# Re-slotting the shared FFN's down products across the block schedule, with a matching tweak to the tail filler count

A Trainium2 kernel in raw Bass, reviewed for correctness before it was run.

## The reference

~~~python
import numpy as np
import jax
import jax.numpy as jnp
def _softmax(x, axis=-1):
    return jax.nn.softmax(x, axis=axis)
def _gelu(x):
    return jax.nn.gelu(x, approximate=True)
def _silu(x):
    return jax.nn.silu(x)
def _sigmoid(x):
    return jax.nn.sigmoid(x)
def _layernorm(x, axis=-1, eps=1e-05):
    m = jnp.mean(x, axis=axis, keepdims=True)
    v = jnp.var(x, axis=axis, keepdims=True)
    return (x - m) / jnp.sqrt(v + eps)
def _scatter_add(tgt, idx, src, axis=0):
    return tgt.at[idx].add(src)
def _segment_sum(src, seg, n):
    return jax.ops.segment_sum(src, seg, n)
kernel_name = 'mk_xattn_ffn_d1_seqx_r4_82780e'
def setup_inputs(seed: int=0):
    np.random.seed(seed)
    _w = jnp.asarray
    def _rec_inputs():
        import jax
        import jax.numpy as jnp
        _rk = jax.random.key(seed)
        x = -0.0005207 + 1.001 * jax.random.normal(jax.random.fold_in(_rk, 1), (4, 1024, 256), jnp.float32)
        _lenS = 1024 - jax.random.randint(jax.random.fold_in(_rk, 7), (4,), 0, max(1, 1024 // 4) + 1, jnp.int32)
        _lenS2 = 77 - jax.random.randint(jax.random.fold_in(_rk, 8), (4,), 0, max(1, 77 // 4) + 1, jnp.int32)
        _ctx_1024P = jax.random.normal(jax.random.fold_in(_rk, 12), (4, 16, 256), jnp.float32)
        _ctx_1024c = jax.random.dirichlet(jax.random.fold_in(_rk, 512), 0.3 * jnp.ones((16,), jnp.float32), (4, 77))
        _ctx_1024t = jnp.einsum('bsk,bkd->bsd', _ctx_1024c, _ctx_1024P)
        _ctx_1024t = _ctx_1024t * jax.lax.rsqrt(jnp.mean(jnp.square(_ctx_1024t)) + 1e-12) * 0.953939
        ctx_1024 = 0.00191187 + 0.999416 * (_ctx_1024t + 0.3 * jax.random.normal(jax.random.fold_in(_rk, 612), (4, 77, 256), jnp.float32))
        _validS = jnp.arange(1024)[None, :] < _lenS[:, None]
        _validS2 = jnp.arange(77)[None, :] < _lenS2[:, None]
        _causal = jnp.tril(jnp.ones((1024, 1024), dtype=bool))
        mask_BxS_ff1 = jnp.where(jnp.ones((4, 1024), dtype=bool), 1.0, 0.0).astype(jnp.float32)
        mask_BxS2_ik0 = jnp.where(jnp.broadcast_to(_validS2[:, :], (4, 77)), 0, 1).astype(jnp.int32)
        return (x, ctx_1024, mask_BxS_ff1, mask_BxS2_ik0)
    x, ctx_1024, mask_BxS_ff1, mask_BxS2_ik0 = _rec_inputs()
    def _L0_xattn_setup():
        import jax, jax.numpy as jnp
        import numpy as np
        B, F, T, D = (8, 64, 32, 256)
        NEG = -1e+30
        key = jax.random.key(seed)
        ks = jax.random.split(key, 10)
        s = 1.0 / np.sqrt(D)
        return {'features': jax.random.normal(ks[0], (B, F, D), jnp.float32), 'masks': jnp.ones((B, F), jnp.float32), 'textual_features': jax.random.normal(ks[1], (B, T, D), jnp.float32), 'q_masks': jax.random.randint(ks[2], (B, T), 0, 2, jnp.int32), 'Ws': jax.random.normal(ks[3], (D, D), jnp.float32) * s, 'W': jax.random.normal(ks[4], (D, D), jnp.float32) * s, 'w': jax.random.normal(ks[5], (D, 1), jnp.float32) * s, 'b': jax.random.normal(ks[6], (1, D), jnp.float32) * s, 'Wcw': jax.random.normal(ks[7], (1, D), jnp.float32) * s, 'bcw': jnp.zeros((1,), jnp.float32), 'Wcb': jax.random.normal(ks[8], (1, D), jnp.float32) * s, 'bcb': jnp.zeros((1,), jnp.float32)}
    _L0_xattn_all = _L0_xattn_setup()
    _L0_xattn_in = {k: v for k, v in _L0_xattn_all.items() if k in ('Ws', 'W', 'w', 'b', 'Wcw', 'bcw', 'Wcb', 'bcb')}
    del _L0_xattn_all
    def _L0_ffn_setup():
        import jax, jax.numpy as jnp
        import numpy as np
        NUM_EXPERTS = 8
        CAP_FACTOR = 1.0
        MIN_CAP = 8
        key = jax.random.key(seed)
        ks = jax.random.split(key, 10)
        G, S, D, H, E = (4, 1024, 256, 1024, NUM_EXPERTS)
        s = 0.02
        return {'x': jax.random.normal(ks[0], (G, S, D), dtype=jnp.float32), 'gate': jax.random.normal(ks[1], (D, E), dtype=jnp.float32) * s, 'W1': jax.random.normal(ks[2], (E, D, H), dtype=jnp.float32) * s, 'b1': jnp.zeros((E, H), dtype=jnp.float32), 'W2': jax.random.normal(ks[3], (E, H, D), dtype=jnp.float32) * s, 'b2': jnp.zeros((E, D), dtype=jnp.float32), 'Ws1': jax.random.normal(ks[4], (D, H), dtype=jnp.float32) * s, 'bs1': jnp.zeros((H,), dtype=jnp.float32), 'Ws2': jax.random.normal(ks[5], (H, D), dtype=jnp.float32) * s, 'bs2': jnp.zeros((D,), dtype=jnp.float32)}
    _L0_ffn_all = _L0_ffn_setup()
    _L0_ffn_in = {k: v for k, v in _L0_ffn_all.items() if k in ('gate', 'W1', 'b1', 'W2', 'b2', 'Ws1', 'bs1', 'Ws2', 'bs2')}
    del _L0_ffn_all
    return {'x': x, 'ctx_1024': ctx_1024, 'mask_BxS_ff1': mask_BxS_ff1, 'mask_BxS2_ik0': mask_BxS2_ik0, 'L0_xattn_Ws': _L0_xattn_in['Ws'], 'L0_xattn_W': _L0_xattn_in['W'], 'L0_xattn_w': _L0_xattn_in['w'], 'L0_xattn_b': _L0_xattn_in['b'], 'L0_xattn_Wcw': _L0_xattn_in['Wcw'], 'L0_xattn_bcw': _L0_xattn_in['bcw'], 'L0_xattn_Wcb': _L0_xattn_in['Wcb'], 'L0_xattn_bcb': _L0_xattn_in['bcb'], 'L0_ffn_gate': _L0_ffn_in['gate'], 'L0_ffn_W1': _L0_ffn_in['W1'], 'L0_ffn_b1': _L0_ffn_in['b1'], 'L0_ffn_W2': _L0_ffn_in['W2'], 'L0_ffn_b2': _L0_ffn_in['b2'], 'L0_ffn_Ws1': _L0_ffn_in['Ws1'], 'L0_ffn_bs1': _L0_ffn_in['bs1'], 'L0_ffn_Ws2': _L0_ffn_in['Ws2'], 'L0_ffn_bs2': _L0_ffn_in['bs2']}
def reference(x, ctx_1024, mask_BxS_ff1, mask_BxS2_ik0, L0_xattn_Ws, L0_xattn_W, L0_xattn_w, L0_xattn_b, L0_xattn_Wcw, L0_xattn_bcw, L0_xattn_Wcb, L0_xattn_bcb, L0_ffn_gate, L0_ffn_W1, L0_ffn_b1, L0_ffn_W2, L0_ffn_b2, L0_ffn_Ws1, L0_ffn_bs1, L0_ffn_Ws2, L0_ffn_bs2):
    import jax
    import jax.numpy as jnp
    def _L0_xattn_ref(features, masks, textual_features, q_masks, Ws, W, w, b, Wcw, bcw, Wcb, bcb):
        import jax, jax.numpy as jnp
        import numpy as np
        B, F, T, D = (8, 64, 32, 256)
        NEG = -1e+30
        txt_proj = jnp.einsum('btd,de->bte', textual_features, Ws)
        feat_proj = jnp.einsum('bfd,de->bfe', features, W)
        h = jnp.tanh(txt_proj[:, None, :, :] + feat_proj[:, :, None, :] + b[None, None, :, :][..., 0, :])
        rho = jnp.einsum('bftd,d->bft', h, w[:, 0])
        qm = q_masks.astype(jnp.float32)
        rho = rho + (1.0 - qm)[:, None, :] * NEG
        att = jax.nn.softmax(rho, axis=-1)
        txt_h = jnp.einsum('bft,btd->bfd', att, textual_features)
        w_s = jnp.tanh(jnp.einsum('bfd,od->bfo', txt_h, Wcw) + bcw)
        b_s = jnp.tanh(jnp.einsum('bfd,od->bfo', txt_h, Wcb) + bcb)
        return w_s * features + b_s
    def _L0_ffn_ref(x, gate, W1, b1, W2, b2, Ws1, bs1, Ws2, bs2):
        import jax, jax.numpy as jnp
        import numpy as np
        NUM_EXPERTS = 8
        CAP_FACTOR = 1.0
        MIN_CAP = 8
        G, S, D = x.shape
        E = gate.shape[1]
        T = G * S
        capacity = max(MIN_CAP, int(CAP_FACTOR * T / E))
        logits = jnp.einsum('gsd,de->gse', x, gate)
        probs = jax.nn.softmax(logits, axis=-1)
        flat_probs = probs.transpose(2, 0, 1).reshape(E, T)
        scores, token_idx = jax.lax.top_k(flat_probs, k=capacity)
        scores = jnp.where(scores > -100000000.0, scores, 0.0)
        flat_x = x.reshape(T, D)
        tok = flat_x[token_idx]
        h = jax.nn.gelu(jnp.einsum('ecd,edh->ech', tok, W1) + b1[:, None, :])
        out_tok = jnp.einsum('ech,ehd->ecd', h, W2) + b2[:, None, :]
        scaled = out_tok * scores[..., None]
        routed = jnp.zeros_like(flat_x).at[token_idx.reshape(-1)].add(scaled.reshape(E * capacity, D)).reshape(G, S, D)
        shared = jax.nn.gelu(jnp.einsum('gsd,dh->gsh', x, Ws1) + bs1)
        shared = jnp.einsum('gsh,hd->gsd', shared, Ws2) + bs2
        return routed + shared
    x = x + _L0_xattn_ref(_layernorm(x, axis=-1), mask_BxS_ff1, ctx_1024, mask_BxS2_ik0, L0_xattn_Ws, L0_xattn_W, L0_xattn_w, L0_xattn_b, L0_xattn_Wcw, L0_xattn_bcw, L0_xattn_Wcb, L0_xattn_bcb)
    x = x + _L0_ffn_ref(_layernorm(x, axis=-1), L0_ffn_gate, L0_ffn_W1, L0_ffn_b1, L0_ffn_W2, L0_ffn_b2, L0_ffn_Ws1, L0_ffn_bs1, L0_ffn_Ws2, L0_ffn_bs2)
    return x
_drawn_inputs = setup_inputs
def setup_inputs(seed=0):
    import zlib
    import numpy as np
    out = dict(_drawn_inputs(seed))
    spreads = {'L0_ffn_b1': (0.0, 0.8),
     'L0_ffn_b2': (0.0, 0.516),
     'L0_ffn_bs1': (0.0, 0.312),
     'L0_ffn_bs2': (0.0, 0.1)}
    factors = {'L0_xattn_b': 8.0, 'L0_ffn_W1': 3.363, 'L0_ffn_W2': 3.135}
    for name, (base, spread) in spreads.items():
        noise = np.random.default_rng([zlib.crc32(name.encode()), seed]).standard_normal(out[name].shape)
        drawn = base * np.exp(spread * noise) if base else spread * noise
        out[name] = jnp.asarray(drawn.astype(out[name].dtype))
    for name, factor in factors.items():
        out[name] = (out[name] * factor).astype(out[name].dtype)
    return out
~~~

## The kernel before

This version passed the check below.

Parts that the change does not touch are left out, as marked.

~~~python
from contextlib import ExitStack
import concourse.bass as bass
from concourse import mybir
F32 = mybir.dt.float32
F32R = mybir.dt.float32r
I32 = mybir.dt.int32
U32 = mybir.dt.uint32
ALU = mybir.AluOpType
ACT = mybir.ActivationFunctionType
AX = mybir.AxisListType
P = 128
BANK = 512
EPS = 1e-5
NEG = 1e30
PAD = -3.0e38
CAP_FACTOR = 1.0
MIN_CAP = 8
RSQRT_MAGIC = 1597463007.0
FIRST_BIT = 29
class Signal:
    def __init__(self, sem):
        self.sem, self.value = sem, 0
class Plan:
    def __init__(self):
        self.queues = {name: [] for name in ("tensor", "vector", "scalar", "gpsimd", "sync")}
    def put(self, engine, emit, after=(), signal=None, by=1):
        self.queues[engine].append((emit, list(after), signal.sem if signal else None, by))
        if signal is None:
            return None
        signal.value += by
        return signal, signal.value
    def run(self, engine, eng):
        reached = {}
        for emit, after, sem, by in self.queues[engine]:
            for signal, value in after:
                if reached.get(id(signal), 0) < value:
                    eng.wait_ge(signal.sem, value)
                    reached[id(signal)] = value
            ins = emit(eng)
            if sem is not None:
                ins.then_inc(sem, by)
BASE = 16512
TANH_ADDS = (1,)
FIRST_TANH_ADDS = (4, 3, 2)
LAST_TAIL_FILL = [0, 2, 0, 2, 2, 1, 1, 0, 1, 1, 2, 0, 2, 0, 2, 0, 1, 0, 1, 0, 1, 0]
GELU_AFTER = 7
LIST_FILL = (4, 5)
PROJECT_SLOTS = (9, 10)
POOL_ADDS = 2
INTERLEAVE = False
PRE_SLOTS = [2, 4, 7, 7, 9, 9, 10, 11, 12]
TAIL_SLOTS = [1, 1, 3, 3, 5, 6, 6, 6, 8, 10, 11, 13, 13, 14, 15, 16, 16, 18, 18, 20, 20, 21]
UP_START = 17
TOP = 229344
def xattn_moe_kernel(nc, x, ctx_rows, ctx_mask, Ws, W, w, b, Wcw, bcw, Wcb, bcb,
                     gate, W1, b1, W2, b2, Ws1, bs1, Ws2, bs2, out, xn2_dram):
    B, S, D = x.shape
    T = ctx_rows.shape[1]
    E, _, H = W1.shape
    C = D // P
    M = H // P
    TOK = BANK
    J = TOK // P
    UPB = S // TOK
    UNITS = B * UPB
    NTOK = B * S
    NT = NTOK // P
    CAP = max(MIN_CAP, int(CAP_FACTOR * NTOK / E))
    A = CAP // P
    G = 4
    I = -(-T // G)
    R = G * I
    BLOCKS = I
    ZB, XB, NB = 3, 6, 3
    JT = P // E
    NH = NT // JT
    HC = 4
    NL = 3
    assert D % P == 0 and CAP == TOK and I <= 32 and NT % JT == 0 and NH == 2 and UNITS % 2 == 0 and P % E == 0
    plan = Plan()
    put = plan.put
    with ExitStack() as ctx:
        cursor = [BASE]
        def sb(name, shape, dt=F32, at=None):
            n = 1
            for k in shape[1:]:
                n *= k
            where = cursor[0] if at is None else at
            if at is None:
                cursor[0] += -(-n * 4 // 32) * 32
            return nc.alloc_sbuf_tensor_at(name, shape, dt, offset=where)
        def signal(name):
            return Signal(ctx.enter_context(nc.semaphore(name)))
        gate_sb = sb("gate_sb", [P, C, E])
        gate_cols = sb("gate_cols", [P, C, 32])
        bs2_rep = sb("bs2_rep", [P, D])
        mask_rep = sb("mask_rep", [P, B, R])
        cww_rep = sb("cww_rep", [P, B, R])
        cwb_rep = sb("cwb_rep", [P, B, R])
        txt_bias = sb("txt_bias", [P, C, B * T])
        window = sb("window", [P, C, 63])
        ident = sb("ident", [P, P])
        ones = sb("ones", [P, P])
        same_expert = sb("same_expert", [P, P])
        earlier_tile = sb("earlier_tile", [P, P])
        expert_of = sb("expert_of", [P, E])
        fold = sb("fold", [P, 32])
        iota_slot = sb("iota_slot", [P, P])
        iota_a = sb("iota_a", [P, A])
        tok_id = sb("tok_id", [P, NT])
        NV = M * E + M + 4 * C
        vec_rows = sb("vec_rows", [NV, P])
        vec = sb("vec", [P, NV])
        bc = sb("bc", [P, 2])
        ln_scratch = [(sb(f"stats{i}", [P, J, 6]), sb(f"mv{i}", [P, J, 2]), sb(f"ve{i}", [P, J]),
                       sb(f"ry{i}", [P, J]), sb(f"ra{i}", [P, J])) for i in range(2)]
        sm = sb("sm", [P, 8, J])
        wb = sb("wb", [P, 2, J])
        lg = sb("lg", [P, J, E])
        lg_t = sb("lg_t", [P, P])
        spare = sb("spare", [P, 2])
        probs = sb("probs", [P, NT, E])
        pt = sb("pt", [P, NH * P])
        eq = sb("eq", [P, NH * P])
        gt = sb("gt", [P, NH * P])
        scan = sb("scan", [P, NH * P])
        cur = sb("cur", [P, 4], I32)
        okbit = sb("okbit", [P, 2], I32)
        cnt = sb("cnt", [P, 8])
        off = sb("off", [P, NH])
        picked = sb("picked", [P, P])
        idx = sb("idx", [P, NL, A], I32)
        score = sb("score", [P, NL, A])
        first = cursor[0]
        z = sb("z", [P, ZB, G * C * TOK])
        feat = sb("feat", [P, 2, C, TOK])
        xn = sb("xn", [P, NB, J, D])
        tr_x = sb("tr_x", [P, C, TOK])
        rho_sb = sb("rho_sb", [P, TOK])
        att = sb("att", [P, J, R])
        att_tmp = sb("att_tmp", [P, J, R])
        w_sb = sb("w_sb", [P, C, D])
        ws_sb = sb("ws_sb", [P, C, D])
        early_end = cursor[0]
        tr_at = cursor[0]
        tr = sb("tr", [P, 2, 2, C, TOK], F32R)
        ws1_at = cursor[0]
        ws1_s = sb("ws1_s", [P, 2, C, H], F32R)
        ws2_sb = sb("ws2_sb", [P, M, D])
        x_at = cursor[0]
        x_ring = sb("x_ring", [P, XB, J, D])
        u_at = cursor[0]
        u = sb("u", [P, 2, M, TOK])
        assert cursor[0] <= TOP, cursor[0]
        cursor[0] = first
        w1_s = [sb("w1_s0", [P, 2, C, H], F32R)]
        w2_s = [sb("w2_s0", [P, 2, M, D], F32R)]
        w1_raw = sb("w1_raw", [P, C, H])
        w2_raw = sb("w2_raw", [P, M, D])
        onehot = sb("onehot", [P, NT, P])
        pick = sb("pick", [P, NT, 32])
        slot_i = sb("slot_i", [P, NT * E], I32)
        slot_c = sb("slot_c", [P, NT, E])
        slot_a = sb("slot_a", [P, NT, E])
        assert cursor[0] <= early_end, (cursor[0], early_end)
        xg_s = sb("xg_s", [P, 2, 2, C, TOK], F32R, at=tr_at)
        w1_s.append(sb("w1_s1", [P, 2, C, H], F32R, at=ws1_at))
        w2_s.append(sb("w2_s1", [P, 2, M, D], F32R, at=ws1_at + 2 * C * H * 4))
        unit_bytes = J * D * 4
        assert ws1_at + 2 * (C * H + M * D) * 4 <= x_at + 2 * unit_bytes
        assert [v % XB for v in (UNITS - 2, UNITS - 1)] == [0, 1]
        xg = sb("xg", [P, 2, A, D], at=x_at + 2 * unit_bytes)
        b2_rep = sb("b2_rep", [P, E, D], at=x_at + 4 * unit_bytes)
        cursor[0] = u_at
        hid = sb("hid", [P, HC, TOK])
        hid_s = sb("hid_s", [P, HC, 2, TOK], F32R)
        y = sb("y", [P, 2, A, D])
        assert cursor[0] <= TOP
        ctx_sb = z[0:T, 2, 0:B * D].rearrange("p (b d) -> p b d", b=B)
        txt_t = z[:, 2, B * D:B * D + C * B * T].rearrange("p (c n) -> p c n", c=C)
        wide = z[:, 2, 2048:2048 + 2 * C * P].rearrange("p (v c m) -> p v c m", v=2, c=C)
        row = z[:, 2, 2560:2560 + 3 * B * R].rearrange("p (v b r) -> p v b r", v=3, b=B)
        mask_i = z[:, 2, 2560 + 3 * B * R:2560 + 3 * B * R + B * T].bitcast(I32)
        assert 2560 + 3 * B * R + B * T <= G * C * TOK
        ws1_raw = u[:, 1, 0:C * H // TOK, :].rearrange("p m s -> p (m s)").rearrange("p (c h) -> p c h", c=C)
        banks = [ctx.enter_context(nc.psum_tensor(f"bank{i}", [P, BANK], F32)) for i in range(8)]
        RHO, UP, DOWN, MISC = (0, 1), (2, 3), (4, 5), (6, 7)
        released = {i: [] for i in range(8)}
        loaded = {}
        def load(name, dst, src, after=()):
            s = signal(f"ld_{name}")
            loaded[name] = put("sync", lambda e: e.dma_start(dst, src), after, s, 16)
# ... lines 193 to 204 left out
        t_work = signal("t_work")
        stored = [signal(f"stored{i}") for i in range(UNITS)]
        xn2_stored = [signal(f"xn2_stored{i}") for i in range(UNITS)]
        gathered = [signal(f"gathered{i}") for i in range(2)]
        scattered = signal("scattered")
# ... lines 210 to 217 left out
        def split_matmul(e, dst, lhs, rhs, start, stop, terms=((1, 0), (0, 1), (0, 0))):
            for n, (a, c) in enumerate(terms):
                ins = e.matmul(dst, lhs(a), rhs(c), start=start and n == 0, stop=stop and n == len(terms) - 1)
            return ins
        def load_x(v, after=()):
# ... lines 223 to 228 left out
        vec_sources = [("b1", b1.rearrange("e (m p) -> (e m) p", p=P)),
# ... lines 230 to 233 left out
                       ("w_col", w.rearrange("(c p) a -> (c a) p", p=P))]
        at, col = 0, {}
        for name, src in vec_sources:
            n = src.shape[0]
            load("v_" + name, vec_rows[at:at + n, :], src)
            col[name] = at
            at += n
        assert at == NV
        load("mask", mask_i, ctx_mask.rearrange("b t -> (b t)").partition_broadcast(P))
        load("bcw", bc[:, 0:1], bcw.partition_broadcast(P))
# ... lines 244 to 280 left out
        def newton(scratch, on_pool, *after):
            _, _, ve, ry, ra = scratch
            t = after[-1]
            if on_pool:
                def op(emit, *after):
                    return put("gpsimd", emit, after, pool_small)
            else:
                op = vec_op
            for _ in range(3):
# ... lines 290 to 345 left out
        def tail_steps(v):
# ... lines 347 to 396 left out
            def rsqrt():
                t = rsqrt_guess(ln_scratch[1], hold["t"])
                hold["t"] = newton(ln_scratch[1], v + 1 < UNITS, t)
            def whole():
                for j in range(J):
# ... lines 402 to 420 left out
            def logits():
                n = MISC[0]
                def mm(e):
                    for c in range(C):
                        for i in (1, 0):
                            for j in range(J):
                                ins = e.matmul(banks[n][32 * j:32 * j + 32, 0:P], gate_cols[:, c, :],
                                               tr[:, v % 2, i, c, j * P:(j + 1) * P].bitcast(F32),
                                               start=c == 0 and i == 1, stop=c == C - 1 and i == 0)
                    return ins
                hold["t"] = pe(mm, tr_ready[v], gate_ok[0], *released[n])
# ... lines 432 to 489 left out
        def down_end(v, j, bank, t):
# ... lines 491 to 494 left out
            if j == J - 1:
                u_free[v % 2] = [t]
                rows = out[v // UPB, (v % UPB) * TOK:(v % UPB + 1) * TOK, :]
                s = put("sync", lambda e: e.dma_start(rows.rearrange("(j p) d -> p j d", p=P), xs), [done],
                        stored[v], 16)
                if v + XB < UNITS:
                    load_x(v + XB, [s])
        def down_steps(v, cuts):
            hold = {}
            def product(j, n):
                bank = DOWN[j % 2]
                hold[j] = down_product(v, j, bank, range(cuts[n], cuts[n + 1]),
                                       [gelu_done[v], loaded["ws2"], *(released[bank] if n == 0 else [])])
            return ([lambda j=j, n=n: product(j, n) for j in range(J) for n in range(len(cuts) - 1)],
                    [lambda j=j: down_end(v, j, DOWN[j % 2], hold[j]) for j in range(J)])
        first_steps = pre_steps(0)
# ... lines 511 to 521 left out
                                  ident[0:T, 0:T])
            return ins
        for c in range(C):
            t = pe(lambda e, c=c: ctx_transposes(e, c), loaded["ctx"], ident_ok)
            t = vec_op(lambda e, c=c: e.tensor_copy(txt_t[:, c, :], banks[4 + c][:, 0:B * T]), t)
            released[4 + c] = [t]
        txt_t_ready = t
        ctx_products = []
        for co in range(C):
            def mm(e, co=co):
                for c in range(C):
                    ins = e.matmul(banks[2 + co][:, 0:B * T], ws_sb[:, c, co * P:(co + 1) * P], txt_t[:, c, :],
                                   start=c == 0, stop=c == C - 1)
                return ins
            ctx_products.append(pe(mm, txt_t_ready, loaded["ws"], *released[2 + co]))
        for step in first_steps[2:5]:
            step()
        for co, t in enumerate(ctx_products):
            t = vec_op(lambda e, co=co: e.tensor_scalar(txt_bias[:, co, :], banks[2 + co][:, 0:B * T],
                                                        vec[:, col["b"] + co:col["b"] + co + 1], None, ALU.add), t,
                       vec_ready[0])
            released[2 + co] = [t]
        txt_ready = [t]
        for step in first_steps[5:]:
            step()
        z_free = {n: [] for n in range(ZB)}
        added, tanhed = {}, {}
        LAST = UNITS * BLOCKS
        def block_of(n):
            v, k = n // BLOCKS, n % BLOCKS
            return v, k, [t for t in range(G * k, G * k + G) if t < T]
        def tanh_adds(n):
            return FIRST_TANH_ADDS[n] if n < len(FIRST_TANH_ADDS) else TANH_ADDS[n % len(TANH_ADDS)]
        def add_block(n):
            v, k, rows = block_of(n)
            zb = z[:, n % ZB, :].rearrange("p (r c s) -> p r c s", r=G, c=C)
            done = {}
            def add_on_vector(emit, after):
                done["vector"] = put("vector", emit, after, v_add)
                added[n] = list(done.values())
            for r, t in enumerate(rows):
                for c in range(C):
                    if r * C + c >= G * C - tanh_adds(n):
                        continue
                    pool = r * C + c >= G * C - tanh_adds(n) - POOL_ADDS
                    emit = lambda e, r=r, t=t, c=c, pool=pool: e.tensor_scalar(
                        zb[:, r, c, :], feat[:, v % 2, c, :], txt_bias[:, c, v // UPB * T + t:v // UPB * T + t + 1],
                        1.0 if pool else None, ALU.add, *([ALU.mult] if pool else []))
                    after = [feat_ready[v], txt_ready[0], *z_free[n % ZB]]
                    if pool:
                        done["pool"] = put("gpsimd", emit, after, pool_add)
                    else:
                        waiting_adds.append(lambda emit=emit, after=after: add_on_vector(emit, after))
        def flush_adds():
            while waiting_adds:
                waiting_adds.pop(0)()
        def tanh_block(n):
            v, _, rows = block_of(n)
            whole = min(len(rows) * C, G * C - tanh_adds(n))
            for i in range(whole, len(rows) * C):
                r, c = i // C, i % C
                t = rows[r]
                put("scalar", lambda e, i=i, t=t, c=c: e.activation(
                    z[:, n % ZB, i * TOK:(i + 1) * TOK], feat[:, v % 2, c, :], ACT.Tanh,
                    bias=txt_bias[:, c, v // UPB * T + t:v // UPB * T + t + 1]),
                    [feat_ready[v], txt_ready[0], *z_free[n % ZB]], a_tanh)
            part = z[:, n % ZB, 0:whole * TOK]
            tanhed[n] = put("scalar", lambda e: e.activation(part, part, ACT.Tanh), added[n], a_tanh)
        def rho_block(n):
            v, k, rows = block_of(n)
            zb = z[:, n % ZB, :].rearrange("p (r c s) -> p r c s", r=G, c=C)
            bank = RHO[v % 2]
            def mm(e):
                for c in range(C):
                    for r, t in enumerate(rows):
                        ins = e.matmul(banks[bank][32 * r:32 * r + 32, :], window[:, c, 31 - k:63 - k],
                                       zb[:, r, c, :], start=(c == 0 and k == 0), stop=(c == C - 1 and t + G >= T))
                return ins
            tok = put("tensor", mm, [tanhed[n], window_ready[0], *(released[bank] if k == 0 else [])], t_rho)
            z_free[n % ZB] = [tok]
            rho_last[v] = tok
        add_block(0)
        flush_adds()
        tanh_block(0)
        add_block(1)
        flush_adds()
        for v, name in enumerate(("Wcw", "Wcb")):
            for c in range(C):
                t = vec_op(lambda e, v=v, c=c, name=name: e.tensor_scalar(
                    wide[:, v, c, :], ones[:], vec[:, col[name] + c:col[name] + c + 1], None, ALU.mult),
                    vec_ready[0], ones_ok)
        wide_ready = t
        t = vec_op(lambda e: e.tensor_scalar(row[:, 0, :, 0:T], mask_i.rearrange("p (b t) -> p b t", b=B), 1.0, NEG,
                                             ALU.subtract, ALU.mult), loaded["mask"], row_ok)
        if R > T:
            vec_op(lambda e: e.memset(row[:, 0, :, T:R], PAD), row_ok)
        for v in range(2):
            def mm(e, v=v):
                for c in range(C):
                    ins = e.matmul(banks[DOWN[v]][:, 0:B * T], wide[:, v, c, :], txt_t[:, c, :],
                                   start=c == 0, stop=c == C - 1)
                return ins
            t = pe(mm, wide_ready, txt_t_ready, *released[DOWN[v]])
            t = vec_op(lambda e, v=v: e.tensor_copy(row[:, 1 + v, :, 0:T],
                                                    banks[DOWN[v]][:, 0:B * T].rearrange("p (b t) -> p b t", b=B)),
                       t, row_ok)
            released[DOWN[v]] = [t]
        for v, rep in enumerate((mask_rep, cww_rep, cwb_rep)):
            t2 = vec_op(lambda e, v=v, rep=rep: e.tensor_copy(
                rep[:].rearrange("p b (g i) -> p b g i", g=G), row[:, v, :, :].rearrange("p b (i g) -> p b g i", g=G)),
                t)
        z_free[2] = [t2]
        gate_ok = [vec_op(lambda e: e.tensor_copy(gate_cols[:, :, 0:E], gate_sb[:]), loaded["gate"], cols0)]
        t = vec_op(lambda e: e.tensor_reduce(expert_of[:], ident[:].rearrange("p (t e) -> p e t", e=E), AX.X, ALU.add),
                   ident_ok)
        vec_op(lambda e: e.tensor_reduce(fold[:], ident[:].rearrange("p (g r) -> p r g", r=32), AX.X, ALU.add),
               ident_ok)
        router_consts = vec_op(lambda e: e.tensor_copy(same_expert[:].rearrange("p (t e) -> p t e", e=E),
                                                       expert_of[:].unsqueeze(1).broadcast_to([P, JT, E])), t)
        earlier_ok = const(lambda e: e.affine_select(out=earlier_tile[:], in_=same_expert[:], compare_op=ALU.is_gt,
                                                     fill=0.0, base=0, pattern=[[1, P]], channel_multiplier=-1),
                           router_consts)
        ws1_ok = []
        def split_ws1(c):
            t = vec_op(lambda e: e.tensor_copy(ws1_s[:, 0, c, :], ws1_raw[:, c, :]), loaded["ws1"])
            ws1_ok[:] = [vec_op(lambda e: e.tensor_tensor(ws1_s[:, 1, c, :], ws1_raw[:, c, :],
                                                          ws1_s[:, 0, c, :].bitcast(F32), ALU.subtract), t)]
            u_free[1] = ws1_ok[:]
        slots = {}
        def at_slots(unit, places, steps):
            for place, step in zip(places, steps, strict=True):
                slots.setdefault(unit * BLOCKS + place, []).append(step)
        at_slots(0, [10, 11], [lambda c=c: split_ws1(c) for c in range(C)])
        for v in range(UNITS):
            if v > 0:
                at_slots(v - 1, PRE_SLOTS, pre_steps(v))
            if v + 1 < UNITS:
                at_slots(v + 1, TAIL_SLOTS if v + 2 < UNITS else [min(p, BLOCKS - 1) for p in TAIL_SLOTS], tail_steps(v))
            if v % 2 == 1 and v + 1 < UNITS:
                for unit, start in ((v - 1, 0), (v, UP_START)):
                    products, biased = up_steps(unit)
                    at_slots(v + 1, range(start + 2, start + 2 + M), biased)
                    at_slots(v + 1, range(start, start + M), products)
                gelu_at = UP_START + M + 1
                at_slots(v + 1, [gelu_at] * 2, [lambda unit=unit: gelu(unit) for unit in (v - 1, v)])
                cuts = (0, M // 2, M) if v + 3 >= UNITS else (0, 3, 6, M)
                n = len(cuts) - 1
                at = gelu_at + 2
                for unit in (v - 1, v):
                    products, ends = down_steps(unit, cuts)
                    busy = [at + i for i in range(2 * n * J) if (at + i) % BLOCKS not in PROJECT_SLOTS][:n * J]
                    at_slots(v + 1, [p + 2 for p in busy[n - 1::n]], ends)
                    at_slots(v + 1, busy, products)
                    at = busy[-1] + 1
        for n in range(LAST):
            v, k, _ = block_of(n)
            if n + 2 < LAST:
                add_block(n + 2)
                if not INTERLEAVE:
                    flush_adds()
            if n + 1 < LAST:
                tanh_block(n + 1)
            rho_block(n)
            for step in slots.pop(n, []):
                step()
            flush_adds()
            if n + 2 < LAST and (n + 2) % BLOCKS == BLOCKS - 1:
                feat_free[(n + 2) // BLOCKS % 2] = added[n + 2] + added[n + 1]
            if n + 1 < LAST and (n + 1) % BLOCKS == BLOCKS - 1:
                feat_free[(n + 1) // BLOCKS % 2] += [tanhed[n + 1]]
        va, vb = UNITS - 2, UNITS - 1
        filler = [lambda steps=slots[n]: [step() for step in steps] for n in sorted(slots)]
        ends = []
        def fill(n=1):
            for _ in range(n):
                due = ends[:]
                ends.clear()
                if filler:
                    filler.pop(0)()
                for end in due:
                    end()
        def last_up(v, m, chunks):
            bank = UP[m % 2]
            t = up_product(v, m, bank, chunks, [tr_ready[v], ws1_ok[0], *released[bank]])
            tr_free[v % 2] = [t]
            return bank, t
        def up_identity(m):
            bank, t = last_up(va, m, range(C))
            up_done[va] = put("scalar", lambda e: e.activation(
                u[:, va % 2, m, :], banks[bank][:], ACT.Identity, bias=vec[:, col["bs1"] + m:col["bs1"] + m + 1]),
                [t, vec_ready[0], *u_free[va % 2]], a_gelu)
            released[bank] = [up_done[va]]
        def up_gelu(m, c):
            bank, t = last_up(vb, m, [c])
            if c == C - 1:
                gelu_done[vb] = put("scalar", lambda e: e.activation(
                    u[:, vb % 2, m, :], banks[bank][:], ACT.Gelu_apprx_tanh,
                    bias=vec[:, col["bs1"] + m:col["bs1"] + m + 1]), [t, *u_free[vb % 2]], a_gelu)
                released[bank] = [gelu_done[vb]]
        def down_piece(v, j, q):
            bank = DOWN[j % 2]
            t = down_product(v, j, bank, range(2 * q, 2 * q + 2),
                             [gelu_done[v], loaded["ws2"], *(released[bank] if q == 0 else [])])
            if q == M // 2 - 1:
                ends.append(lambda: down_end(v, j, bank, t))
        def down_pieces(v):
            return [lambda j=j, q=q: down_piece(v, j, q) for j in range(J) for q in range(M // 2)]
        leftover = filler[:]
        filler[:] = [lambda m=m: up_identity(m) for m in range(M)]
        for i, step in enumerate(tail_steps(vb)):
            step()
            fill(LAST_TAIL_FILL[i])
            if i == GELU_AFTER:
                fill(M - sum(LAST_TAIL_FILL[:i + 1]))
                gelu(va)
                put("scalar", lambda e: e.activation(spare[:, 1:2], spare[:, 0:1], ACT.Exp), [spare_ok], a_small)
                filler += leftover + down_pieces(va)
        filler += [lambda m=m, c=c: up_gelu(m, c) for m in range(M) for c in range(C)] + down_pieces(vb)
        early_free = [probs_ready[vb], tanhed[LAST - 1], rho_last[vb], tr_ready[vb], (stored_xn2 := (xn2_stored[vb], 16))]
        w_free = {0: list(early_free), 1: []}
        w_ready = {}
        raw_free = {"w1": list(early_free), "w2": list(early_free)}
        def load_expert(ex):
            load(f"w1_{ex}", w1_raw[:], W1[ex].rearrange("(c p) h -> p c h", p=P), raw_free["w1"])
            load(f"w2_{ex}", w2_raw[:], W2[ex].rearrange("(m p) d -> p m d", p=P), raw_free["w2"])
        def split_expert(ex):
            k = ex % 2
            for name, raw, parts in (("w1", w1_raw, w1_s[k]), ("w2", w2_raw, w2_s[k])):
                t = put("scalar", lambda e, raw=raw, parts=parts: e.activation(parts[:, 0], raw[:], ACT.Copy),
                        [loaded[f"{name}_{ex}"], *w_free[k]], a_split)
                t = put("gpsimd", lambda e, raw=raw, parts=parts: e.tensor_tensor(
                    parts[:, 1], raw[:], parts[:, 0].bitcast(F32), ALU.subtract), [t], pool_split)
                raw_free[name] = [t]
                w_ready[name, ex] = t
        load_expert(0)
        split_expert(0)
        load_expert(1)
        for hf in range(NH):
            n = MISC[hf]
            t = pe(lambda e, hf=hf, n=n: e.transpose(
                banks[n][:, 0:P], probs[:, hf * JT:(hf + 1) * JT, :].rearrange("p t e -> p (t e)"), ident[:]),
                probs_ready[vb], *released[n])
            t = vec_op(lambda e, hf=hf, n=n: e.tensor_copy(pt[:, hf * P:(hf + 1) * P], banks[n][:, 0:P]), t)
            released[n] = [t]
        pt_ready = t
        cur_i, cand_i = cur[:, 0:1], cur[:, 1:2]
        vec_op(lambda e: e.memset(cur_i, 0))
        cand_ready = vec_op(lambda e: e.memset(cand_i, 1 << FIRST_BIT))
        TOTAL = RHO[0]
        tot_ps = banks[TOTAL]
        for bit in range(FIRST_BIT, -1, -1):
            t = vec_op(lambda e: e.tensor_scalar(gt[:], pt[:], cand_i.bitcast(F32), None, ALU.is_ge, ALU.add,
                                                 accum_out=cnt[:, 0:1]), cand_ready, pt_ready)
            t = pe(lambda e: e.matmul(tot_ps[:, 0:1], same_expert[:], cnt[:, 0:1], start=True, stop=True),
                   t, router_consts, *released[TOTAL])
            fill()
            t = vec_op(lambda e, bit=bit: e.tensor_scalar(okbit[:, 0:1], tot_ps[:, 0:1], float(CAP), float(1 << bit),
                                                          ALU.is_ge, ALU.mult), t)
            released[TOTAL] = [t]
            if bit:
                cand_ready = vec_op(lambda e, bit=bit: e.scalar_tensor_tensor(
                    out=cand_i, in0=okbit[:, 0:1], scalar=1 << (bit - 1), in1=cur_i, op0=ALU.bitwise_or,
                    op1=ALU.bitwise_or), t)
            cur_ready = vec_op(lambda e: e.tensor_tensor(cur_i, okbit[:, 0:1], cur_i, ALU.bitwise_or), t, cand_ready)
        thr = cur_i.bitcast(F32)
        t_above = vec_op(lambda e: e.tensor_scalar(gt[:], pt[:], thr, None, ALU.is_gt, ALU.add,
                                                   accum_out=cnt[:, 0:1]), cur_ready)
        t = pe(lambda e: e.matmul(tot_ps[:, 0:1], same_expert[:], cnt[:, 0:1], start=True, stop=True), t_above,
               *released[TOTAL])
        fill()
        t_eq = vec_op(lambda e: e.tensor_scalar(eq[:], pt[:], thr, None, ALU.is_equal), t_above)
        left = vec_op(lambda e: e.tensor_scalar(cnt[:, 1:2], tot_ps[:, 0:1], -1.0, float(CAP), ALU.mult, ALU.add), t)
        released[TOTAL] = [left]
        def ranks(src, ready):
            for hf in range(NH):
                part = slice(hf * P, (hf + 1) * P)
                t = vec_op(lambda e, part=part: e.tensor_tensor_scan(scan[:, part], src[:, part], src[:, part], 0.0,
                                                                     ALU.add, ALU.bypass), ready)
            t = vec_op(lambda e: e.tensor_copy(cnt[:, 2:2 + NH], scan[:].rearrange("p (h k) -> p h k", h=NH)[:, :, P - 1]), t)
            def mm(e):
                e.matmul(tot_ps[:, 0:1], earlier_tile[:], cnt[:, 2:3], start=True, stop=True)
                e.matmul(tot_ps[:, 1:2], same_expert[:], cnt[:, 2:3], start=True, stop=False)
                return e.matmul(tot_ps[:, 1:2], earlier_tile[:], cnt[:, 3:4], start=False, stop=True)
            t = pe(mm, t, earlier_ok, *released[TOTAL])
            fill()
            t = vec_op(lambda e: e.tensor_copy(off[:], tot_ps[:, 0:NH]), t)
            released[TOTAL] = [t]
            return t
        t = ranks(eq, t_eq)
        for hf in range(NH):
            part = slice(hf * P, (hf + 1) * P)
            t2 = vec_op(lambda e, part=part, hf=hf: e.tensor_scalar(scan[:, part], scan[:, part], off[:, hf:hf + 1],
                                                                    cnt[:, 1:2], ALU.add, ALU.is_le), t, left)
        t = vec_op(lambda e: e.tensor_tensor(eq[:], eq[:], scan[:], ALU.mult), t2)
        chosen = vec_op(lambda e: e.tensor_tensor(gt[:], gt[:], eq[:], ALU.add), t)
        t = ranks(gt, chosen)
        for hf in range(NH):
            part = slice(hf * P, (hf + 1) * P)
            t2 = vec_op(lambda e, part=part, hf=hf: e.scalar_tensor_tensor(
# ... lines 821 to 854 left out
        LIST, SLOTS = MISC
        def sum_list(ex, quarters=(None,)):
            for q in quarters:
                tiles = range(NT) if q is None else range(q * NT // 4, (q + 1) * NT // 4)
                ready = marked[ex] if q is None else mark_slots(ex, q)
                def mm(e, tiles=tiles):
                    for tile in tiles:
# ... lines 862 to 906 left out
        SUM = {0: (4, 5), 1: (0, 1)}
# ... lines 908 to 928 left out
        def expert_down(ex, m):
            k, h = ex % 2, m % HC
            sums = SUM[k]
            def mm(e):
                for a in range(A):
                    dst = banks[sums[a // 2]][:, a % 2 * D:(a % 2 + 1) * D]
                    for n, (i, j) in enumerate(((1, 0), (0, 1), (0, 0))):
                        ins = e.matmul(dst, hid_s[:, h, i, a * P:(a + 1) * P], w2_s[k][:, j, m, :],
                                       start=(m == 0 and n == 0 and a % 2 == 0), stop=(m == M - 1 and n == 2),
                                       skip_group_check=True)
                return ins
# ... lines 940 to 942 left out
        def expert_out(ex):
# ... lines 944 to 954 left out
            score_free[ex % NL] = [rows[-1]]
            before = [scatters[ex - 1]] if ex else [(s, 16) for s in stored]
            for a in range(A):
                where = bass.IndirectOffsetOnAxis(idx[:, ex % NL, a:a + 1].bitcast(U32), 0)
# ... lines 959 to 963 left out
        for ex in range(2):
            mark(ex)
            fill(LIST_FILL[ex])
            sum_list(ex, range(4))
            fold_list(ex)
            gather(ex)
        b2_loaded = load("b2", b2_rep[:], b2.rearrange("e d -> (e d)").partition_broadcast(P),
                         [(stored[v], 16) for v in (4, 5)])
        fill(len(filler) + 1)
        for h in range(HC):
            hid_free[h] = [*u_free[0], *u_free[1]]
# ... lines 975 to 978 left out
        LAG = 2
# ... lines 980 to 983 left out
        for ex in range(E):
            for m in range(M):
# ... lines 986 to 990 left out
                expert_down(ex, m)
                if m == 0 and ex + 2 < E:
                    load_expert(ex + 2)
                    mark(ex + 2)
                if m < 4 and ex + 2 < E:
                    mark_slots(ex + 2, m)
                if m == 2 and ex + 1 < E:
                    turn_gathered(ex + 1)
                if m == 4 and ex + 2 < E:
                    sum_list(ex + 2)
                if m == 5 and ex + 2 < E:
                    fold_list(ex + 2)
                    gather(ex + 2)
# ... lines 1004 to 1023 left out
_INS = ['x', 'ctx_1024', 'mask_BxS2_ik0', 'L0_xattn_Ws', 'L0_xattn_W', 'L0_xattn_w', 'L0_xattn_b', 'L0_xattn_Wcw',
        'L0_xattn_bcw', 'L0_xattn_Wcb', 'L0_xattn_bcb', 'L0_ffn_gate', 'L0_ffn_W1', 'L0_ffn_b1', 'L0_ffn_W2',
        'L0_ffn_b2', 'L0_ffn_Ws1', 'L0_ffn_bs1', 'L0_ffn_Ws2', 'L0_ffn_bs2']
def kernel(**inputs):
# ... lines 1028 to 1033 left out
    for name in _INS:
        a = _np.ascontiguousarray(inputs[name])
        arrays[f"in_{name}_dram"] = a
        args.append(nc.dram_tensor(f"in_{name}_dram", a.shape, _mybir.dt.from_np(a.dtype), kind="ExternalInput").ap())
    shape = tuple(inputs['x'].shape)
    out = nc.dram_tensor("out_0_dram", shape, _mybir.dt.float32, kind="ExternalOutput").ap()
    xn2 = nc.dram_tensor("xn2_dram", (shape[0] * shape[1], shape[2]), _mybir.dt.float32, kind="Internal").ap()
# ... lines 1041 to 1044 left out
~~~

## The change

The change moves the shared FFN's second matrix product (the "down" pieces) to block slots where TensorE has less to do. It builds one list of `clear` slots per pair of units. That list avoids the projection slots (slot 30 excepted) and, when another pair follows, the eight slots in which the up products of the next pair's first unit run. The first unit of a pair keeps three cuts and the second uses two, so the work ends soon after the next pair starts. `LIST_FILL` drops from 4 to 3, to fit the shorter list of steps left after the last block.

~~~diff
--- before.py
+++ after.py
@@ -43,9 +43,9 @@
 TANH_ADDS = (1,)
 FIRST_TANH_ADDS = (4, 3, 2)
 LAST_TAIL_FILL = [0, 2, 0, 2, 2, 1, 1, 0, 1, 1, 2, 0, 2, 0, 2, 0, 1, 0, 1, 0, 1, 0]
 GELU_AFTER = 7
-LIST_FILL = (4, 5)
+LIST_FILL = (3, 5)
 PROJECT_SLOTS = (9, 10)
 POOL_ADDS = 2
 INTERLEAVE = False
 PRE_SLOTS = [2, 4, 7, 7, 9, 9, 10, 11, 12]
@@ -663,17 +663,18 @@
                     at_slots(v + 1, range(start + 2, start + 2 + M), biased)
                     at_slots(v + 1, range(start, start + M), products)
                 gelu_at = UP_START + M + 1
                 at_slots(v + 1, [gelu_at] * 2, [lambda unit=unit: gelu(unit) for unit in (v - 1, v)])
-                cuts = (0, M // 2, M) if v + 3 >= UNITS else (0, 3, 6, M)
-                n = len(cuts) - 1
-                at = gelu_at + 2
+                another = v + 3 < UNITS
+                clear = [p for p in range(gelu_at + 2, 5 * BLOCKS) if p % BLOCKS not in PROJECT_SLOTS[:1 + (p > gelu_at + 9)]
+                         and not (another and 2 * BLOCKS <= p < 2 * BLOCKS + M)]
                 for unit in (v - 1, v):
+                    cuts = (0, 3, 6, M) if another and unit == v - 1 else (0, M // 2, M)
+                    n = len(cuts) - 1
                     products, ends = down_steps(unit, cuts)
-                    busy = [at + i for i in range(2 * n * J) if (at + i) % BLOCKS not in PROJECT_SLOTS][:n * J]
+                    busy, clear = clear[:n * J], clear[n * J:]
                     at_slots(v + 1, [p + 2 for p in busy[n - 1::n]], ends)
                     at_slots(v + 1, busy, products)
-                    at = busy[-1] + 1
         for n in range(LAST):
             v, k, _ = block_of(n)
             if n + 2 < LAST:
                 add_block(n + 2)
~~~

## The check

The check is the build for the chip, then a run in the instruction-level simulator with its race detector on. The run must end, and the outputs must be finite and agree with the reference within bounds. The ways it can end:

A. it passes
B. a data race: two accesses to the same memory (SBUF, PSUM or DRAM) that nothing orders, a PSUM bank conflict among them
C. a semaphore race: a wait that different increments can meet, or an increment or clear that is not ordered with a wait and can change what the wait sees
D. deadlock or hang: instructions wait on each other for ever, whether the build finds the cycle, the simulator stops, or the run times out
E. NaN or inf turns up in an output or on the way
F. wrong values: finite, but they differ from the reference by more than the check allows
G. a read of memory that was never written or still holds another tile's data, or an access out of bounds
H. the build refuses the kernel: no space, an operand or instruction that the hardware rules do not allow, or a check of the builder such as low-precision accumulation
I. the chip stops the program with an error

## The review, before the run

Constants: UNITS=8, BLOCKS=20, M=8, J=4, `gelu_at`=26. Slots below are relative to unit v+1. Pairs are scheduled at v=1, 3, 5, and `another` is true for v=1 and v=3.

**Slot list.** With `another`, `clear` drops 29 but keeps 30, because `PROJECT_SLOTS[:1 + (p > gelu_at + 9)]` is `(9,)` up to p=35. It also drops 40..47, 49 and 50. It begins 28, 30..39, 48, 51, 52. Only eleven slots precede 40, while unit v-1 with cuts (0,3,6,8) needs n*J=12.
- Its j=3 pieces land at 38 (m 0-2), 39 (m 3-5) and 48 (m 6-7). Its last `down_end` lands at 50.
- In the old version the twelve were 28, 31..41, with the last end at 43.

**u, even half (least trusted).** `u` has two halves indexed by `v % 2`, so units v-1 and v+1 share one.
- The next pair starts at slot 40. Up products of unit v+1 run at 40..47 and its `biased` steps at 42..49 (`range(start + 2, start + 2 + M)`).
- The body of `biased` is not shown. Its twin `up_identity` writes `u[:, va % 2, m, :]` after the product token and `*u_free[va % 2]`.
- `u_free` is read when the step is emitted. `down_end` refreshes it only at j == J-1, now slot 50, after all eight biased writes. Those writes therefore carry an older token, or none.

Before the change, TensorE order covered the stale token. The j=3 pieces ran at 39, 40, 41, and in slot 40 the down piece was registered before up product m=0. Each biased write waits for an up product queued behind the down piece reading the same m. The Trainium skill's TensorE page says matmuls complete in program order.

After the change, m=0..5 are still covered, since slots 38 and 39 precede 40. For m=6 and 7 the up products are at 46 and 47, but the down piece reading `u[:, 0, 6:8, 384:512]` is at 48. Biased m=6 (slot 48) and m=7 (slot 49) wait on products that precede the reader. In absolute slots, the reader is at 88 and the writers at 88 and 89; for the next pair, 128 and 128/129.

**Incidental ordering.** Vector adds in iteration n wait on `z_free`, set by `rho_block(n - 1)`. At n=89 that is rho(88), which TensorE runs before the down piece of slot 88. The tail step at place 8 lies between reader and writer in emission order. It is not shown; a Vector wait there on the down piece, or on a TensorE instruction queued after it, would help. The split of steps over slots makes that unlikely. With rho(88) waiting for tanh(88), Vector can write before TensorE reads, so values would also be at risk.

**u, odd half.** Unit v has cuts (0,4,8) at 51..58. Its j=3 pieces are at 57 and 58. The next up products start at 57, registered after the down piece, with biased from 59. Biased m=0 follows the m 0-3 piece and m=1 follows the m 4-7 piece. Safe.

**DOWN banks.** Ends of unit v-1 are at 33, 36, 39, 50. First pieces reusing a bank are at 35 and 38, then 51, 53, 55 and 57 for unit v, whose ends are at 54, 56, 58, 60. Every `released[bank]` is renewed before reuse. Bank 5 stays open from 38 to 50, but the old code also held a DOWN bank open across projection slots.

**Last pair, v=5.** Unit 4 takes 28, 30..36 and unit 5 takes 37..44. Unit 4's last end is at 38, before `up_identity` writes the even half. Leftover slots are 40..44 and 46: six, against seven before. That matches `LIST_FILL` dropping by one, and `fill(len(filler) + 1)` drains the rest. Safe.

**Counts and reloads.** `strict=True` holds: 12 or 8 products and 4 ends per unit. `load_x(6)` moves to absolute slot 90 and `load_x(7)` to 100, before their pre steps at 102 and 122. No semaphore gains or loses a producer, and no wait points forward in a cycle. Shapes, dtypes and numerics are unchanged.

Chances: A 8%, B 80%, C 1%, D 2%, E 1%, F 6%, G 1%, H 1%, I 0%.

Forecast: B

## The result

The version failed with a data race.

~~~text
RaceCondition: Single-core race (core 0)
READ(u_109) without proper synchronization with prior op WRITE(u_109) which is DVE instruction #749, but this READ is only synchronized with DVE instructions through #739.
Prior Instruction I-7843 : DVE TensorScalarPtr wait:S[t_work]>=77 out=[dt.float32@u_109_set+3072:[[8192, 128], [1, 512]]] in=[dt.float32@bank2_set:[[512, 128], [1, 512]], dt.float32@vec_67_set+70:[[80, 128], [1, 1]]] op0=AluOpType.add reverse0=False op1=AluOpType.bypass reverse1=False apply_transpose=False is_tensor_scalar_addr=False is_scalar_tensor_tensor=False is_tensor_tensor_scan=False negate_second_output=False  update:S[v_chain]++1
Current Instruction I-3762 :  PE Matmult out=[dt.float32@bank5_set:[[512, 128], [1, 256]]] in=[dt.float32@ws2_sb_107_set+1536:[[2048, 128], [1, 256]], dt.float32@u_109_set+3456:[[8192, 128], [1, 128]]] start_tensor_calc=False stop_tensor_calc=False tile_size=(128, 128) tile_position=(0, 0) 
~~~

## The repair

A later version passed the same check. Against the failing version:

~~~diff
--- before.py
+++ after.py
@@ -659,19 +659,19 @@
                 at_slots(v + 1, TAIL_SLOTS if v + 2 < UNITS else [min(p, BLOCKS - 1) for p in TAIL_SLOTS], tail_steps(v))
             if v % 2 == 1 and v + 1 < UNITS:
                 for unit, start in ((v - 1, 0), (v, UP_START)):
                     products, biased = up_steps(unit)
                     at_slots(v + 1, range(start + 2, start + 2 + M), biased)
                     at_slots(v + 1, range(start, start + M), products)
                 gelu_at = UP_START + M + 1
                 at_slots(v + 1, [gelu_at] * 2, [lambda unit=unit: gelu(unit) for unit in (v - 1, v)])
                 another = v + 3 < UNITS
-                clear = [p for p in range(gelu_at + 2, 5 * BLOCKS) if p % BLOCKS not in PROJECT_SLOTS[:1 + (p > gelu_at + 9)]
+                clear = [p for p in range(gelu_at + 1, 5 * BLOCKS) if p % BLOCKS not in PROJECT_SLOTS[:1 + (p > gelu_at + 9)]
                          and not (another and 2 * BLOCKS <= p < 2 * BLOCKS + M)]
                 for unit in (v - 1, v):
                     cuts = (0, 3, 6, M) if another and unit == v - 1 else (0, M // 2, M)
                     n = len(cuts) - 1
                     products, ends = down_steps(unit, cuts)
                     busy, clear = clear[:n * J], clear[n * J:]
                     at_slots(v + 1, [p + 2 for p in busy[n - 1::n]], ends)
                     at_slots(v + 1, busy, products)
         for n in range(LAST):
~~~

## Why

**What the message names.** `u` is `[P, 2, M, TOK]`, so half 0 holds row m at element 512·m.
- The DVE write at `u_109_set+3072` covers 512 elements: half 0, m=6. It reads `bank2`, which is `UP[6 % 2]`, and `vec_67_set+70`, which fits the bs1 column for m=6 if bs1 follows the M·E=64 b1 columns. It is a `biased` step.
- The PE read starts at 3456 = 3072 + 384, so it is m=6, columns 384 to 511, which is j=3. It uses `ws2_sb` at 1536 = 6·256 and writes `bank5`, which is `DOWN[3 % 2]`. It is the down piece with m 6 and 7, j=3.

A unit's own down pieces wait on `gelu_done[v]`, which follows that unit's biased writes. So the unsynchronized write belongs to the next unit that shares the half: unit v+1 against unit v-1.

**The arithmetic.** With `gelu_at`=26 and `another` true, `range(gelu_at + 2, 5 * BLOCKS)` begins at 28. The list drops 29 by the projection test, and drops 40 to 47 by `not (another and 2 * BLOCKS <= p < 2 * BLOCKS + M)`. Before slot 40 it holds 28 and 30 to 39, which is 11 places. Cuts `(0, 3, 6, M)` for J=4 need 12. The twelfth piece, m 6 and 7 of j=3, falls to slot 48, and its `down_end` to 50.

The next pair's up product m=6 is at slot 46 and its biased write at 48; those for m=7 are at 47 and 49. In the code shown, `u_free[v % 2] = [t]` for unit v-1 is renewed only in the `down_end` at 50. So even if the hidden `biased` body lists `u_free`, it takes an older token, or none. The up product it waits on stands ahead of the down piece in TensorE's queue.

In the simulated run Vector wrote row m=6 first, and the down piece then read it. The tool finds the read synchronized only through DVE #739, while the write is #749.

In the version before, the j=3 pieces stood at 39, 40 and 41. Every up product m came after the piece that read row m, so TensorE's order covered the stale token.

**The repair.** Its only changed line is `range(gelu_at + 1, 5 * BLOCKS)`. It adds slot 27, which passes the projection test since 27 % 20 = 7. The twelve places are now 27, 28 and 30 to 39, all before slot 40. Every up product of unit v+1 is queued behind every down piece of unit v-1, so each biased write waits on something after the read.

The last `down_end` moves to 41, before the first biased step at 42, so `u_free` is also fresh when that step is emitted. Slot 27 still follows the GELU steps at 26, and the piece waits on `gelu_done[v]`. This cures the order and does not merely quiet the checker. It still rests on slot arithmetic: no assertion ties the count to slot 40.

The second unit now takes 48 and 51 to 57. Its last end is at 59, registered ahead of the biased m=0 step in that slot. The `LIST_FILL` change stays in the repaired version and has nothing to do with the race.

**Not settled.** Both pairs v=1 and v=3 have this layout, and the message shows only one of them. The m=7 row has the same gap but is not in the message. The run stopped at the race, so the size of any output error is unknown.

## On a chip

It would probably do harm: TensorE could read unit v+1's biased, pre-GELU row in place of unit v-1's GELU output, giving wrong sums for the fourth group of 128 tokens in that unit. This rests on the code, where no wait orders the two, and on the Trainium skill's big-picture page, which says the engines run in parallel and unsynchronized access to the same memory is a real hazard. The simulated run did perform the write first; no chip run is shown.

## The review in hindsight

The forecast of B was right, and the reported access is one the review named: "the down piece reading `u[:, 0, 6:8, 384:512]` is at 48", against the biased write of m=6.

The deciding step was a count: "Only eleven slots precede 40, while unit v-1 with cuts (0,3,6,8) needs n*J=12." It was then joined to the emission-time reading of `u_free`, which is refreshed at slot 50, and to the reason the earlier version passed: "TensorE order covered the stale token."

The review also looked for an accidental wait that might still order the pair. It found that the `z_free` token on which Vector's adds in iteration n=89 wait comes from the previous block's rho product, which TensorE runs before the down piece. It left open the hidden tail step at place 8, and the run shows that nothing there helped.

It found no fault in the odd half, the DOWN banks or the last pair, and the later passing version, which changes only the start of the range, fits that. No real flaw in the review shows against the run.

## What to carry to other kernels

When work is moved between slots of a static schedule, count the places left against the pieces to be placed, and look where the overflow lands. A wait list read at emission holds only tokens already recorded, so a buffer may have been safe only because one engine's queue put the reader ahead of the product that the next writer waits for. Before moving the reader, name the wait or queue position that orders it before each row's next write, and check every row, the last ones above all.
